# A change to a kernel

A Trainium2 kernel in raw Bass for eight cores. Each change is traced through the code before it is run; then its result is given, and at the end why.

## The inputs

From the reference program:

~~~python
kernel_name = 'mk_sandwich_d1_jaxref_1024_da26eb'
def setup_inputs(seed: int = 0):
    np.random.seed(seed)
    _w = jnp.asarray
    def _L0_attn_setup():
        import jax, jax.numpy as jnp
        import numpy as np
        import math
        EMB = 1024
        HEADS = 16
        W_STD = 0.02
        key = jax.random.key(seed)
        kx, kk, kq, kv, ku = jax.random.split(key, 5)
        b, t, e = (2, 2048, EMB)
        x = jax.random.normal(kx, (b, t, e), dtype=jnp.float32)
        Wk = jax.random.normal(kk, (e, e), dtype=jnp.float32) * W_STD
        Wq = jax.random.normal(kq, (e, e), dtype=jnp.float32) * W_STD
        lim = 1.0 / math.sqrt(e)
        Wv = jax.random.uniform(kv, (e, e), dtype=jnp.float32, minval=-lim, maxval=lim)
        Wu = jax.random.uniform(ku, (e, e), dtype=jnp.float32, minval=-lim, maxval=lim)
        bu = jnp.zeros((e,), dtype=jnp.float32)
        return {'x': x, 'Wk': Wk, 'Wq': Wq, 'Wv': Wv, 'Wu': Wu, 'bu': bu}
    _L0_attn_in = _L0_attn_setup()
    def _L0_ffn_setup():
        import jax, jax.numpy as jnp
        import numpy as np
        R = 64
        key = jax.random.key(seed)
        k1, k2, k3 = jax.random.split(key, 3)
        B, S, D_IN, D_OUT = (8, 4096, 1024, 1024)
        x = jax.random.normal(k1, (B, S, D_IN), dtype=jnp.float32)
        weight = jax.random.normal(k2, (D_OUT, D_IN), dtype=jnp.float32) * (1.0 / np.sqrt(D_IN))
        disha = jax.random.normal(k3, (R, D_OUT), dtype=jnp.float32) * 0.01
        return {'x': x, 'weight': weight, 'disha': disha}
    _L0_ffn_in = _L0_ffn_setup()
    _d = {
        "L0_attn_x": _L0_attn_in["x"],
        "L0_attn_Wk": _L0_attn_in["Wk"],
        "L0_attn_Wq": _L0_attn_in["Wq"],
        "L0_attn_Wv": _L0_attn_in["Wv"],
        "L0_attn_Wu": _L0_attn_in["Wu"],
        "L0_attn_bu": _L0_attn_in["bu"],
        "L0_ffn_weight": _L0_ffn_in["weight"],
        "L0_ffn_disha": _L0_ffn_in["disha"],
    }
    _x0 = _d["L0_attn_x"]
    _d["L0_attn_x"] = jax.random.normal(jax.random.fold_in(jax.random.key(seed), 1), (16, 2048, 1024), dtype=_x0.dtype)
    del _x0
    return _d
~~~

## The kernel

This version passes the check below. Parts that the changes do not touch are left out, as marked.

~~~python
import contextlib
import numpy as np
import ml_dtypes
import concourse.bass as bass
import concourse.mybir as mybir
from concourse.bass_utils import run_bass_kernel_spmd
F32 = mybir.dt.float32
BF16 = mybir.dt.bfloat16
AF = mybir.ActivationFunctionType
ALU = mybir.AluOpType
NB = 2
T = 2048
D = 1024
NTC = 16
NDC = 8
NFC = 8
NW = 4
NUN = NB * NW * NFC
NST = 16
NG = NUN * NST
NGL = NG - NFC * NST
NIT = NB * NTC
QR = 10
EPS = 1e-5
SCALE = 0.125
class Chain:
    def __init__(self, eng, sem):
        self.eng, self.sem, self.n = eng, sem, 0
    def tick(self, inst):
        inst.then_inc(self.sem, 1)
        self.n += 1
    def wait(self):
        self.eng.wait_ge(self.sem, self.n)
class Timetable:
    def __init__(self):
        self.order = []
        self.at = {}
        self.fill = [[] for _ in range(NG)]
        self.head = [[] for _ in range(4)]
        self.tail = []
        self.done = {}
        self.ends = [-9, -9]
        self.due = []
        for n in range(NG // 8 - 1):
            if n % 2 or 8 * n >= NGL:
                self.due.append((8 * n + 10, [("A", n)]))
        for tc in range(NTC):
            self.due.append((self.ln_step(tc) + 12, [("L", tc, 0), ("L", tc, 1)]))
        self.due.sort()
        for c in range(4):
            self.head[c] = [("K", 0, 0, c)]
            if c < 2:
                self.head[c] += [("Q", 0, c, 0)]
            self.head[c] += [("V", 0, 0, 2 * c), ("V", 0, 0, 2 * c + 1)]
            for g in self.head[c]:
                self.enter(g)
        for b in range(NB):
            for w in range(NW):
                self.window(b, w)
        n0 = NIT - 2
# ... lines 61 to 65 left out
    def enter(self, g):
        self.at[g] = len(self.order)
        self.order.append(g)
    @staticmethod
    def step(s):
        if s < NGL:
            u, st = divmod(s, NST)
            return u, st // 8, st % 8
        sub, k = divmod(s - NGL, NST * NFC // 2)
        return NUN - NFC + k // 8, sub, k % 8
    @staticmethod
    def parts(g):
        if g[0] == "gap":
            return g[1]
        if g[0] == "K":
            return NDC - g[2]
        if g[0] == "Q":
            return g[3] + 1
        if g[0] == "A":
            return 2 if 8 * g[1] >= NGL else 4
        if g[0] in ("X", "L"):
            return 4
        return 16 if g[0] == "V" else 8
    @staticmethod
    def weight(g):
        return {"V": 0.5, "X": 0.28, "L": 0.28, "A": 0.28}.get(g[0], 1.0)
    def lay(self, groups, s0, s1):
        def attempt(rate):
            t, ends, due, out = float(s0), list(self.ends), list(self.due), []
            todo = list(groups)
            while todo or (due and due[0][0] < s1):
                if due and due[0][0] <= t:
                    now = due.pop(0)[1]
                elif todo:
                    now = [todo.pop(0)]
                else:
                    t = max(t, due[0][0])
                    continue
                for g in now:
                    if g[0] == "gap":
                        t += g[1]
                        continue
                    t = max(t, ends[-2] + 2)
                    n = self.parts(g)
                    took = max(n * self.weight(g) / rate, 1.0)
                    run = {}
                    for i in range(n):
                        run.setdefault(int(t + i * took / n), []).append(i)
                    out.append((g, run))
                    t += took
                    ends = [ends[-1], max(run)]
            return t, ends, due, out
        lo, hi = 0.5, 40.0
        for _ in range(30):
            mid = (lo + hi) / 2
            if attempt(mid)[0] > s1:
                lo = mid
            else:
                hi = mid
        _, self.ends, self.due, out = attempt(hi)
        for g, run in out:
            self.enter(g)
            for s, i in run.items():
                self.fill[s].append((g, i[0], i[-1] + 1))
            self.done[g] = max(run)
    @staticmethod
    def ln_step(tc):
        return NFC * NST * (1 + tc // 7) + 4 + 18 * (tc % 7)
    def window(self, b, w):
        wi = b * NW + w
        s0 = wi * NFC * NST
        y = [[("Y", (wi - 1) * 4 + t, h) for h in range(2)] for t in range(4)]
        x = [[("X", (wi - 1) * 4 + t, h) for h in range(2)] for t in range(4)]
        f = [[("F", (wi - 1) * 4 + t, h) for h in range(2)] for t in range(4)]
        if w == 0:
            late = [y[0], y[1] + x[0], f[0], y[2] + x[1], f[1], y[3] + x[2], f[2] + x[3],
                    [("gap", 2)] + f[3]]
            for fc in range(NFC):
                g = [("Q", b, 1, 0)] if b and fc == 0 else []
                if fc < 7:
                    g += [("K", b, fc + 1, q) for q in range(4)]
                    g += [("Q", b, 0, fc + 1), ("Q", b, 1, fc + 1)]
                p = fc // 2 + 1
                if p < 4:
                    g += [("V", b, p, 4 * (fc % 2) + i) for i in range(4)]
                if wi:
                    g += late[fc]
                lead = 5 if wi == 0 and fc == 0 else 0
                self.lay(g, s0 + fc * NST + lead, s0 + (fc + 1) * NST - 1)
        elif w < 3:
            q = [("Q", b, w + 1, fc) for fc in range(NFC)]
            self.due += [(s0 + 16 * fc - 15, [q[fc]]) for fc in range(2, NFC)]
            self.due.sort()
            self.lay([q[0], q[1]], s0, s0 + 14)
            gap = ("gap", 2)
            self.lay([*y[0], *y[1], gap, *x[0], gap, *f[0], *y[2], *x[1], gap, *f[1], *y[3], *x[2],
                      gap, *f[2], *x[3], gap, *f[3]], s0 + 15, s0 + 127)
        elif b + 1 < NB:
            gap = ("gap", 2)
            self.lay([], s0, s0 + 14)
            self.lay([*y[0], *y[1], *x[0], gap, *f[0], *y[2], *x[1], gap, *f[1], *y[3], *x[2], gap,
                      *f[2]], s0 + 15, s0 + 94)
            self.lay([*x[3]] + [("K", b + 1, 0, i) for i in range(4)] + [*f[3], ("Q", b + 1, 0, 0)]
                     + [("V", b + 1, 0, i) for i in range(8)], s0 + 94, s0 + 126)
        else:
            gap = ("gap", 2)
            n = NIT - 4
            self.lay([], s0, s0 + 14)
            yl, xl, fl = [[[(k, n + i, h) for h in range(2)] for i in range(2)] for k in "YXF"]
            self.lay([*y[0], *y[1], gap, *x[0], gap, *f[0], *y[2], *x[1], gap, *f[1], *y[3]],
                     s0 + 15, s0 + 73)
            self.lay([*x[2], gap, *f[2], *yl[0], *x[3], gap, *f[3], *yl[1], *xl[0], gap,
                      *fl[0], ("gap", 4), *xl[1], gap, *fl[1]], s0 + 74, s0 + 126)
    def services(self):
        self.dve = [[] for _ in range(NG + len(self.tail) + 1)]
        self.sp = [[] for _ in range(NG + len(self.tail) + 1)]
        self.pool = [[] for _ in range(NG + len(self.tail) + 1)]
        self.wq_order = [(b, w, fc) for b in range(NB) for w in (0, 2, 3) for fc in range(NFC)]
        chain = []
# ... lines 185 to 187 left out
        def put(s, it):
            self.sp[s].append(it)
        def drain(s, upto=None, most=1):
            while chain and (most > 0 or upto in chain):
# ... lines 192 to 200 left out
                elif it[0] == "Lc":
                    if it[1] + 1 < NTC:
                        put(s + 1, ("xl", it[1] + 1))
        def after(g, s):
            if g[0] == "V":
                self.dve[s].append(("ev", g))
                if g[3] == 7 and (g[2] + 2 < 4 or g[1] + 1 < NB):
                    nb, np_ = (g[1], g[2] + 2) if g[2] + 2 < 4 else (g[1] + 1, g[2] - 2)
                    self.pool[s].append(("wv", nb, np_))
            elif g[0] == "K":
                self.dve[s].append(("ev", g))
                if g[3] == 3:
                    nb, nf = (g[1], g[2] + 2) if g[2] + 2 < 8 else (g[1] + 1, g[2] - 6)
                    if nb < NB:
                        self.pool[s].append(("wk", nb, nf))
                        mask.append((s + 6, ("mk", nb, nf)))
            elif g[0] == "Q":
                self.dve[s].append(("ev", g))
                if g[2]:
                    i = self.wq_order.index((g[1], 0 if g[2] == 1 else g[2], g[3])) + 2
                    if i < len(self.wq_order):
                        self.pool[s].append(("wq", i))
                        mask.append((s + 6, ("mq", i)))
            elif g[0] == "Y":
                drain(s, ("Yc", g[1] - 1), 0)
                self.dve[s].append(("ev", g))
                chain.extend([("Ya", g[1])] if g[2] == 0 else
                             [(i, g[1]) for i in ("Yb", "Yc", "Yd", "Ye", "Yf")])
                if g[2] == 1:
                    if (g[1] + 2) // 4 == g[1] // 4 and g[1] + 2 < NIT - 2:
                        put(s + 1 if s < NG else s, ("ao", g[1] + 2))
            elif g[0] == "A":
                self.dve[s].append(("ev", g))
                u, sub, _ = self.step(8 * g[1])
                if not (8 * g[1] >= NGL and sub):
                    put(s + 1 if s < NG else s, ("ob", g[1]))
                if u % NFC == NFC - 1 and not (8 * g[1] >= NGL and sub):
                    n = u // NFC * 4 + (2 * sub if 8 * g[1] >= NGL else 0)
                    put(s + 3 if s < NG else s, ("ao", n))
                    put(s + 3 if s < NG else s, ("ao", n + 1))
            elif g[0] == "X":
                self.dve[s].append(("ev", g))
            elif g[0] == "L":
                self.dve[s].append(("ev", g))
                if g[2] == 1:
                    put(s + 1, ("ls", g[1]))
            else:
                drain(s, ("Fd", g[1] - 1), 0)
                self.dve[s].append(("ev", g))
                chain.extend([("Fa", g[1])] if g[2] == 0 else
                             [("Fb", g[1]), ("Fc", g[1]), ("Fd", g[1])])
        mask = [(0, ("mk", 0, 1)), (0, ("mq", 1)), (7, ("mk", 0, 2)), (7, ("mq", 2))]
        room = 0.0
        self.pool[0] = [("wk", 0, 2), ("wq", 2), ("wv", 0, 2)]
        for s in range(NG):
            u, st = divmod(s, NST)
            wi, fc = divmod(u, NFC)
            k = s - wi * NFC * NST
            if s >= NGL and st % 8 == 7:
                self.dve[s].append(("norm", s // 8))
            elif s < NGL and st == NST - 1:
                self.dve[s] += [("norm", 2 * u), ("norm", 2 * u + 1)]
            if 8 <= s < 72 and s % 4 == 0:
# ... lines 264 to 299 left out
def build_nc():
    tt = Timetable()
    nc = bass.Bass("TRN2", target_bir_lowering=False)
    x_d = nc.dram_tensor("x", [NB, T, D], F32, kind="ExternalInput").ap()
    w_d = {k: nc.dram_tensor(k, [D, D], F32, kind="ExternalInput").ap()
           for k in ("wk", "wq", "wu", "wf")}
    w_d["wv"] = nc.dram_tensor("wv", [512, 2048], F32, kind="ExternalInput").ap()
    bu_d = nc.dram_tensor("bu", [1, D], F32, kind="ExternalInput").ap()
    disha_d = nc.dram_tensor("disha", [64, D], F32, kind="ExternalInput").ap()
    mku_d = nc.dram_tensor("mku", [128, 128], BF16, kind="ExternalInput").ap()
    mkl_d = nc.dram_tensor("mkl", [128, 128], BF16, kind="ExternalInput").ap()
    ln_d = nc.dram_tensor("ln_b", [T, D], BF16).ap()
    o_d = nc.dram_tensor("o_b", [2, D, 512], BF16).ap()
    out_d = nc.dram_tensor("out", [NB, T, D], F32, kind="ExternalOutput").ap()
    es = contextlib.ExitStack()
    def sb(name, shape, dt):
        return es.enter_context(nc.sbuf_tensor(name, shape, dt))
    def pst(name, n):
        return es.enter_context(nc.psum_tensor(name, [128, n], F32))
    def sem(name):
        return es.enter_context(nc.semaphore(name))
    kfm = sb("kfm", [128, NFC * T], BF16)
    vp = sb("vp", [128, NTC * 16 * 65], BF16)
    lnxt = sb("lnxt", [128, NDC * T], BF16)
    qf = sb("qf", [128, QR * 512], BF16)
    wut = sb("wut", [128, NDC * D], BF16)
    wft = sb("wft", [128, NDC * D], BF16)
    wkb = [sb(f"wkb{j}", [128, D], BF16) for j in range(2)]
    wqb = [sb(f"wqb{j}", [128, D], BF16) for j in range(2)]
    wvb = [sb(f"wvb{j}", [128, NDC * 256], BF16) for j in range(2)]
    pt = [sb(f"pt{j}", [128, 1024], BF16) for j in range(4)]
    ob = [sb(f"ob{j}", [128, 512], BF16) for j in range(2)]
    aot = [sb(f"aot{j}", [128, D], BF16) for j in range(2)]
    xt = [sb(f"xt{j}", [128, D], F32) for j in range(3)]
    yt = sb("yt", [128, D], F32)
    xt.append(yt)
    obt = [sb(f"obt{j}", [128, 512], BF16) for j in range(2)]
    lnt = sb("lnt", [128, D], BF16)
    ft = sb("ft", [128, D], F32)
    lnb = [sb(f"lnb{j}", [128, D], BF16) for j in range(3)]
    lnx2 = sb("lnx2", [128, D], BF16)
# ... lines 341 to 346 left out
    def fam(pfx):
        t = sb(pfx, [128, 2 * 18], F32)
        return [dict(st=t[:, 18 * j:18 * j + 12], mv=t[:, 18 * j + 12:18 * j + 14],
                     mean=t[:, 18 * j + 12:18 * j + 13], var=t[:, 18 * j + 13:18 * j + 14],
                     rstd=t[:, 18 * j + 14:18 * j + 15], nb=t[:, 18 * j + 15:18 * j + 16],
                     ve=t[:, 18 * j + 16:18 * j + 17], nm=t[:, 18 * j + 17:18 * j + 18])
                for j in range(2)]
# ... lines 354 to 356 left out
    psF = [pst("psF0", 512), pst("psF1", 512)]
    lnp = [lnb[0], lnb[1], lnb[2], lnx2]
    d2 = aot[0]
    ld_mask, ld_bu, ld_disha = sem("ld_mask"), sem("ld_bu"), sem("ld_disha")
    ld_wk = [sem(f"ld_wk{j}") for j in range(2)]
    ld_wq = [sem(f"ld_wq{j}") for j in range(2)]
    ld_wv = [sem(f"ld_wv{j}") for j in range(2)]
    ld_wu, ld_wf = sem("ld_wu"), sem("ld_wf")
    m_wk, m_wq, d2_rdy, weff = sem("m_wk"), sem("m_wq"), sem("d2_rdy"), sem("weff")
    ld_x = [sem(f"ld_x{j}") for j in range(4)]
    ln1_st, ln1a, ln1b = sem("ln1_st"), sem("ln1a"), sem("ln1b")
    idn_v, tr_mm, tr_ev = sem("idn_v"), sem("tr_mm"), sem("tr_ev")
    st_ln = sem("st_ln")
    ln_ld1 = sem("ln_ld1")
    ones_v = sem("ones_v")
    s_mm, p_exp, av_mm, nrm = sem("s_mm"), sem("p_exp"), sem("av_mm"), sem("nrm")
    f_mm, f_ev = sem("f_mm"), sem("f_ev")
    st_ob = [sem(f"st_ob{j}") for j in range(2)]
# ... lines 375 to 382 left out
    def sync_program(e):
        def lnx_dst(tc):
            return lnxt[:].rearrange("p (dc t) -> p dc t", dc=NDC)[:, :, tc * 128:(tc + 1) * 128]
# ... lines 386 to 397 left out
        for s in range(NG + len(tt.tail) + 1):
            for it in tt.sp[s]:
                if it[0] == "ao":
# ... lines 401 to 404 left out
                    if n >= 2:
                        e.wait_ge(f_mm, tt.at[("Y", n - 2, 1)] + 1)
                    done = 64 * (wi + 1) if wi < NB * NW - 1 else 64 * (wi + 1 + t // 2)
                    e.wait_ge(st_ob[0], done)
# ... lines 409 to 412 left out
                elif it[0] == "ob":
# ... lines 414 to 417 left out
                    q0, nq = (2 * sub, 2) if 8 * n >= NGL else (0, 4)
                    e.wait_ge(f_ev, tt.at[("A", n)] + 1)
                    if fc == 0 and wi >= 2:
                        e.wait_ge(f_mm, tt.at[("Y", (wi - 2) * 4 + 3, 1)] + 1)
                    e.dma_start(o_d[wi % 2, fc * 128:(fc + 1) * 128, q0 * 128:(q0 + nq) * 128],
                                obt[k % 2][:, 0:nq * 128]).then_inc(st_ob[k % 2], 16)
# ... lines 424 to 428 left out
                elif it[0] == "ls":
                    tc = it[1]
                    e.wait_ge(f_ev, tt.at[("L", tc, 1)] + 1)
                    e.dma_start(ln_d[tc * 128:(tc + 1) * 128, :], lnt[:]).then_inc(st_ln, 16)
                elif it[0] == "xo":
                    n = it[1]
                    if n < 2:
                        e.wait_ge(ln1a, NTC)
                    else:
                        e.wait_ge(st_out[n % 2], 16 * (n // 2))
                    e.dma_start(xt[n % 2][:], x_d[n // NTC, (n % NTC) * 128:(n % NTC + 1) * 128, :]
                                ).then_inc(ld_x[n % 2], 16)
                elif it[0] == "xl":
                    tc = it[1]
                    if tc == 0:
                        e.wait_ge(ln1a, NTC)
                    else:
                        e.wait_ge(ln1b, tc)
                    e.dma_start(xt[2][:], x_d[1, tc * 128:(tc + 1) * 128, :]).then_inc(ld_x[2], 16)
                else:
                    tc = it[1]
                    e.wait_ge(st_ln, 16 * (tc + 1))
                    if tc == 0:
                        e.wait_ge(f_mm, tt.at[("Q", 0, 3, 7)] + 1)
                    e.dma_start(lnx_dst(tc), ln_d[tc * 128:(tc + 1) * 128, :]
                                .rearrange("p (dc t) -> p dc t", dc=NDC)).then_inc(ln_ld1, 16)
        for j in range(2):
            e.wait_ge(st_out[j], 16 * NIT // 2)
    def pe_program(e):
        def s_step(s):
# ... lines 459 to 461 left out
            if u == 0:
                e.wait_ge(f_ev, max(tt.at[("Q", 0, 0, 0)], tt.at[("K", 0, 0, s // 4)]) + 1)
            elif s % NST == 0 or (s >= NGL and sub == 0 and j == 0):
                e.wait_ge(f_ev, max(tt.at[("Q", b, w, fc)], tt.at[("K", b, fc, 3)]) + 1)
            if s >= 2:
                e.wait_ge(p_exp, s - 1)
# ... lines 468 to 476 left out
            for i in range(2):
# ... lines 478 to 481 left out
                m = e.matmul(ps[:, 512 + i * 256:512 + (i + 1) * 256], kfm[64:128, k0:k0 + 128],
                             qf[64:128, q0:q0 + 256], start=(i == 0), stop=True,
                             tile_position=(64, 0), skip_group_check=True)
            m.then_inc(s_mm, 1)
        def av_unit(s):
            u, kc = divmod(s, NST)
            b, w, fc = u // 32, (u // 8) % 4, u % 8
            p = pt[s % 4]
            if s == 0:
                e.wait_ge(ones_v, 1)
            if u == 0:
                e.wait_ge(f_ev, tt.at[("V", 0, 0, kc // 2)] + 1)
            elif kc == 0 and w == 0 and fc % 2 == 0:
                e.wait_ge(f_ev, tt.at[("V", b, fc // 2, 7)] + 1)
            e.wait_ge(p_exp, s + 1)
            for h in range(2):
                if kc == 0 and u:
                    e.wait_ge(nrm, 2 * u - 1 + h)
                v0 = (kc * 16 + fc * 2 + h) * 65
                for qb in range(4):
                    m = e.matmul(psO[h][:, qb * 66:qb * 66 + 65],
                                 p[:, h * 512 + qb * 128:h * 512 + (qb + 1) * 128],
                                 vp[:, v0:v0 + 65], start=(kc == 0 and qb == 0),
                                 stop=(kc == NTC - 1), skip_group_check=True)
            m.then_inc(av_mm, 1)
        def av_step(s):
            if s < NGL:
# ... lines 509 to 517 left out
            for i in range(2):
                kc = 2 * j + i
                for h in range(2):
                    for qb in range(2):
                        v0 = (kc * 16 + fc * 2 + h) * 65
                        c0 = (h * 2 + qb) * 66
                        m = e.matmul(ps[:, c0:c0 + 65],
# ... lines 525 to 528 left out
                                     skip_group_check=True)
            m.then_inc(av_mm, 1)
        def ln_wait(b, c):
            if b == 0:
                e.wait_ge(tr_ev, 8 * (c + 1))
            else:
                e.wait_ge(ln_ld1, 64 * (c + 1))
        def group(g, lo, hi):
            gi = tt.at[g]
            ps = psF[gi % 2]
            if lo == 0 and gi >= 2:
                e.wait_ge(f_ev, gi - 1)
            if g[0] == "K":
                _, b, fc, q = g
                if lo == 0:
                    e.wait_ge(m_wk, b * NFC + fc + 1)
                    if fc == 0:
                        ln_wait(b, q)
                for i in range(lo, hi):
                    dc = fc + i
# ... lines 549 to 551 left out
            elif g[0] == "Q":
                _, b, w, fc = g
                qi = tt.wq_order.index((b, 0 if w == 1 else w, fc))
                if lo == 0:
                    e.wait_ge(m_wq, qi + 1)
                    if fc == 0 and w < 2:
                        ln_wait(b, w)
                for i in range(lo, hi):
                    m = e.matmul(ps[:, :], wqb[qi % 2][:, i * 128:(i + 1) * 128],
                                 lnxt[:, i * T + w * 512:i * T + (w + 1) * 512],
                                 start=(i == 0), stop=(i == fc))
            elif g[0] == "V":
                _, b, p, tp = g
                if lo == 0:
                    e.wait_ge(ld_wv[p % 2], 16 * (b * 2 + p // 2 + 1))
                    if p == 0:
                        ln_wait(b, tp // 2)
                for i in range(lo, hi):
                    k, dc = divmod(i, NDC)
                    t0 = dc * T + (2 * tp + k) * 128
                    m = e.matmul(ps[:, k * 256:(k + 1) * 256], lnxt[:, t0:t0 + 128],
                                 wvb[p % 2][:, dc * 256:(dc + 1) * 256],
                                 start=(i == 0), stop=(dc == NDC - 1), skip_group_check=True)
            elif g[0] == "A":
                n = g[1]
                u, sub, _ = tt.step(8 * n)
                q0 = 2 * sub if 8 * n >= NGL else 0
                e.wait_ge(nrm, n + 1)
                for i in range(lo, hi):
                    m = e.matmul(ps[:, i * 128:(i + 1) * 128],
                                 ob[u % 2][:, (q0 + i) * 128:(q0 + i + 1) * 128], idn[:],
                                 start=(i == 0), stop=True, skip_group_check=True)
            elif g[0] in ("X", "L"):
# ... lines 585 to 588 left out
                for i in range(lo, hi):
                    dc = 4 * half + i
                    m = e.matmul(ps[:, i * 128:(i + 1) * 128], src[:, dc * 128:(dc + 1) * 128],
                                 idn[:], start=(i == 0), stop=True, skip_group_check=True)
            elif g[0] == "Y":
                _, n, half = g
                src, q0 = aot[n % 2], 0
                if n >= NIT - 2:
                    src, q0 = wvb[0], (n % 2) * D
                    if lo == 0:
                        e.wait_ge(f_ev, tt.at[("A", NG // 8 - 1)] + 1)
                elif lo == 0:
                    e.wait_ge(ld_ao[n % 2], 16 * (n // 2 + 1))
                    e.wait_ge(ld_wu, 128)
                for i in range(lo, hi):
                    m = e.matmul(ps[:, :], src[:, q0 + i * 128:q0 + (i + 1) * 128],
                                 wut[:, i * D + half * 512:i * D + (half + 1) * 512],
                                 start=(i == 0), stop=(i == NDC - 1))
            else:
                _, n, half = g
                if lo == 0:
                    e.wait_ge(f_ev, tt.at[("X", n, 1)] + 1)
                    e.wait_ge(weff, 8)
                for i in range(lo, hi):
# ... lines 613 to 615 left out
            if hi == tt.parts(g):
                m.then_inc(f_mm, 1)
        def turn(tc):
            for h in range(2):
# ... lines 620 to 634 left out
        for i, g in enumerate(first):
# ... lines 636 to 638 left out
            if i in (4, 8):
                s_step(i // 2 - 2)
                s_step(i // 2 - 1)
        e.wait_ge(tr_ev, 2 * NTC)
        def paired(s):
            return s // (NFC * NST) % NW == 0
        def fill(s):
            for g, lo, hi in tt.fill[s]:
                group(g, lo, hi)
# ... lines 648 to 692 left out
    def act_program(e):
        def normalise(tc):
            e.wait_ge(ln1_st, tc + 1)
            if tc >= 4:
                e.wait_ge(tr_mm, 2 * (tc - 3))
            f = fam1[tc % 2]
            e.activation(lnp[tc % 4][:], xt[tc % 4][:], AF.Identity, bias=f["nb"],
                         scale=f["rstd"]).then_inc(ln1a, 1)
        def turned(tc):
            for h in range(2):
                e.wait_ge(tr_mm, 2 * tc + h + 1)
                dst = lnxt[:].rearrange("p (dc t) -> p dc t", dc=NDC)
                e.activation(dst[:, 4 * h:4 * h + 4, tc * 128:(tc + 1) * 128],
                             psO[h][:, :].rearrange("p (dc t) -> p dc t", dc=4), AF.Copy
                             ).then_inc(tr_ev, 1)
        def exp(s):
            e.wait_ge(s_mm, s + 1)
            if s >= 4:
                e.wait_ge(av_mm, s - 3)
            e.activation(pt[s % 4][:, :], psS[s % 2][:, :], AF.Exp, scale=SCALE
                         ).then_inc(p_exp, 1)
# ... lines 714 to 728 left out
    def dve_program(e):
        own = Chain(e, dve_own)
        def stats(f, src):
            e.bn_stats(f["st"][:, 0:6], src[:, 0:512])
            own.tick(e.bn_stats(f["st"][:, 6:12], src[:, 512:1024]))
        def moments(f):
            own.wait()
            own.tick(e.bn_aggr(f["mv"], f["st"]))
            own.wait()
            e.tensor_scalar(f["ve"], f["var"], EPS, None, ALU.add).then_inc(v_rdy, 1)
        def evict(g):
            gi = tt.at[g]
            ps = psF[gi % 2]
            e.wait_ge(f_mm, gi + 1)
            if g[0] == "K":
                _, b, fc, q = g
                if b:
                    e.wait_ge(s_mm, ((b * NW - 1) * NFC + fc + 1) * NST)
                op = e.tensor_copy(kfm[:, fc * T + q * 512:fc * T + (q + 1) * 512], ps[:, :])
            elif g[0] == "Q":
                _, b, w, fc = g
                u = (b * NW + w) * NFC + fc
                if u >= QR:
                    e.wait_ge(s_mm, (u - QR + 1) * NST)
                op = e.tensor_copy(qf[:, (u % QR) * 512:(u % QR + 1) * 512], ps[:, :])
            elif g[0] == "V":
                _, b, p, tp = g
                if b:
                    e.wait_ge(av_mm, ((b * NW - 1) * NFC + 2 * p + 2) * NST)
                op = e.tensor_copy(
                    vp[:].rearrange("p (tc g c) -> p tc g c", tc=NTC, g=16)
                    [:, 2 * tp:2 * tp + 2, 4 * p:4 * p + 4, 0:64],
                    ps[:, :].rearrange("p (tc g c) -> p tc g c", tc=2, g=4))
            elif g[0] == "A":
                k = a_order.index(g[1])
                w = 128 * tt.parts(g)
                u, sub, _ = tt.step(8 * g[1])
                if 8 * g[1] >= NGL and sub:
                    fc = u % NFC
                    op = e.tensor_copy(wvb[0][:].rearrange("p (t c) -> p t c", t=2)
                                       [:, :, fc * 128:(fc + 1) * 128],
                                       ps[:, 0:w].rearrange("p (t c) -> p t c", t=2))
                else:
                    if k >= 2:
                        e.wait_ge(st_ob[k % 2], 16 * (k // 2))
                    op = e.tensor_copy(obt[k % 2][:, 0:w], ps[:, 0:w])
            elif g[0] == "X":
                _, n, h = g
                if n and h == 0:
                    e.wait_ge(f_mm, tt.at[("F", n - 1, 1)] + 1)
                elif n == 0 and h == 0:
                    e.wait_ge(tr_mm, 2 * NTC)
                op = e.tensor_copy(lnx2[:, h * 512:(h + 1) * 512], ps[:, :])
            elif g[0] == "L":
# ... lines 783 to 786 left out
            elif g[0] == "Y":
# ... lines 788 to 790 left out
                elif h == 0:
                    e.wait_ge(ln1a, NTC)
                op = e.tensor_tensor(yt[:, h * 512:(h + 1) * 512], ps[:, :],
                                     bub[:, h * 512:(h + 1) * 512], ALU.add)
            else:
# ... lines 796 to 798 left out
                op = e.tensor_copy(ft[:, h * 512:(h + 1) * 512], ps[:, :])
            op.then_inc(f_ev, 1)
        def norm(n):
            u, sub, _ = tt.step(8 * n)
            ps, j = psO[n % 2], n % 2
            if 8 * n < NGL:
                o3 = ps[:, 0:264].rearrange("p (qb c) -> p qb c", qb=4)
                e.wait_ge(av_mm, (u + 1) * NST)
                own.tick(e.reciprocal(rct[j][:], o3[:, :, 64]))
                own.wait()
                if u >= 2 and j == 0:
                    e.wait_ge(f_mm, tt.at[("A", 2 * (u - 2) + 1)] + 1)
                e.tensor_tensor(ob[u % 2][:].rearrange("p (qb h s) -> p qb h s", qb=4, h=2)
                                [:, :, j, :], o3[:, :, 0:64],
# ... lines 813 to 815 left out
            o4 = ps[:, 0:264].rearrange("p (h qb c) -> p h qb c", h=2, qb=2)
            e.wait_ge(av_mm, (n + 1) * 8)
            own.tick(e.reciprocal(rct[j][:].rearrange("p (h qb) -> p h qb", h=2),
                                  o4[:, :, :, 64]))
            own.wait()
            if n - 2 >= NGL // 8:
                e.wait_ge(f_mm, tt.at[("A", n - 2)] + 1)
            else:
                e.wait_ge(f_mm, tt.at[("A", 2 * (u - 2) + 1)] + 1)
            e.tensor_tensor(ob[u % 2][:, sub * 256:(sub + 1) * 256].rearrange(
                                "p (qb h s) -> p h qb s", qb=2, h=2),
# ... lines 827 to 829 left out
        def mask_wk(b, fc):
            n = b * NFC + fc
            e.wait_ge(ld_wk[n % 2], 16 * (n // 2 + 1))
            e.tensor_mul(wkb[n % 2][:, 0:128], wkb[n % 2][:, 0:128], mkl[:]).then_inc(m_wk, 1)
        def mask_wq(i):
            fc = tt.wq_order[i][2]
            e.wait_ge(ld_wq[i % 2], 16 * (i // 2 + 1))
            c = wqb[i % 2][:, fc * 128:(fc + 1) * 128]
            e.tensor_mul(c, c, mku[:]).then_inc(m_wq, 1)
        def ln1_head(tc):
            f = fam1[tc % 2]
            e.wait_ge(ld_x[tc % 4], 16 * (tc // 4 + 1))
            if tc >= 2:
                e.wait_ge(ln1a, tc - 1)
            stats(f, xt[tc % 4])
            moments(f)
            e.tensor_scalar(f["nm"], f["mean"], -1.0, None, ALU.mult).then_inc(v_rdy, 1)
# ... lines 847 to 865 left out
        for s in range(NG + len(tt.tail) + 1):
            for it in tt.dve[s]:
# ... lines 868 to 882 left out
                elif it[0] == "La":
                    tc = it[1]
                    e.wait_ge(ld_x[2], 64 + 16 * (tc + 1))
                    if tc == 0:
                        e.wait_ge(ln1a, NTC)
                    e.bn_stats(fam1[tc % 2]["st"][:, 0:6], xt[2][:, 0:512])
                elif it[0] == "Lb":
# ... lines 890 to 892 left out
                elif it[0] == "Lc":
# ... lines 894 to 896 left out
                    if tc < 2:
                        e.wait_ge(tr_mm, 2 * NTC)
                    else:
                        e.wait_ge(f_mm, tt.at[("L", tc - 2, 1)] + 1)
                    e.tensor_scalar(lnb[tc % 2][:], xt[2][:], f["mean"], f["rstd"],
                                    ALU.subtract, ALU.mult).then_inc(ln1b, 1)
                elif it[0] == "Ya":
                    n = it[1]
                    e.wait_ge(f_ev, tt.at[("Y", n, 0)] + 1)
                    e.bn_stats(famy[n % 2]["st"][:, 0:6], yt[:, 0:512])
                elif it[0] == "Yb":
                    n = it[1]
                    f = famy[n % 2]
                    e.wait_ge(f_ev, tt.at[("Y", n, 1)] + 1)
                    own.tick(e.bn_stats(f["st"][:, 6:12], yt[:, 512:1024]))
                    moments(f)
# ... lines 913 to 916 left out
                    e.tensor_scalar(f["nb"], f["mean"], f["rstd"], -1.0, ALU.mult, ALU.mult)
# ... lines 918 to 929 left out
                elif it[0] == "Yf":
# ... lines 931 to 935 left out
                    elif n:
                        e.wait_ge(f_mm, tt.at[("X", n - 1, 1)] + 1)
                    else:
                        e.wait_ge(tr_mm, 2 * NTC)
                    e.tensor_scalar(lnb[2][:], xt[n % 2][:], f["mean"], f["rstd"],
                                    ALU.subtract, ALU.mult).then_inc(ln2_b, 1)
# ... lines 942 to 951 left out
                    own.tick(e.tensor_scalar(f["nb"], f["mean"], f["rstd"],
                                             famy[n % 2]["nb"], ALU.mult, ALU.subtract))
                    own.wait()
                    own.tick(e.tensor_scalar(x[:], x[:], f["nb"], None, ALU.subtract))
# ... lines 956 to 958 left out
                elif it[0] == "Fa":
                    n = it[1]
                    e.wait_ge(f_ev, tt.at[("F", n, 0)] + 1)
                    e.bn_stats(famf[n % 2]["st"][:, 0:6], ft[:, 0:512])
                elif it[0] == "Fb":
                    n = it[1]
                    f = famf[n % 2]
                    e.wait_ge(f_ev, tt.at[("F", n, 1)] + 1)
                    own.tick(e.bn_stats(f["st"][:, 6:12], ft[:, 512:1024]))
                    moments(f)
# ... lines 969 to 972 left out
                    own.tick(e.tensor_scalar(f["nb"], f["mean"], f["rstd"],
                                             famy[n % 2]["nb"], ALU.mult, ALU.subtract))
                    own.wait()
                    own.tick(e.tensor_scalar(x[:], x[:], f["nb"], None, ALU.subtract))
# ... lines 977 to 982 left out
    def pool_program(e):
        def load_wk(b, fc):
            n = b * NFC + fc
            if n >= 2:
                pb, pf = divmod(n - 2, NFC)
                e.wait_ge(f_mm, tt.at[("K", pb, pf, 3)] + 1)
            e.dma_start(wkb[n % 2][:, 0:(NDC - fc) * 128],
                        w_d["wk"][fc * 128:(fc + 1) * 128, fc * 128:D]).then_inc(ld_wk[n % 2], 16)
        def load_wq(i):
            fc = tt.wq_order[i][2]
            if i >= 2:
                pb, pw, pf = tt.wq_order[i - 2]
                e.wait_ge(f_mm, tt.at[("Q", pb, 1 if pw == 0 else pw, pf)] + 1)
            e.dma_start(wqb[i % 2][:, 0:(fc + 1) * 128],
                        w_d["wq"][fc * 128:(fc + 1) * 128, 0:(fc + 1) * 128]
                        ).then_inc(ld_wq[i % 2], 16)
        def load_wv(b, p):
            n = b * 4 + p
            if n >= 2:
                e.wait_ge(f_mm, tt.at[("V", (n - 2) // 4, (n - 2) % 4, 7)] + 1)
            e.dma_start(wvb[n % 2][:], w_d["wv"][p * 128:(p + 1) * 128, :]
                        ).then_inc(ld_wv[n % 2], 16)
        own = Chain(e, pool_own)
        own.tick(e.memset(mhalf[:], -0.5))
        own.wait()
        for tc in range(NTC):
            f = fam1[tc % 2]
            e.wait_ge(v_rdy, 2 * tc + 2)
            if tc >= 2:
                e.wait_ge(ln1a, tc - 1)
            own.tick(e.tensor_tensor(f["rstd"], f["ve"], mhalf[:], ALU.pow))
            own.wait()
            e.tensor_tensor(f["nb"], f["nm"], f["rstd"], ALU.mult).then_inc(ln1_st, 1)
            if tc in (1, 9):
                load_wk(0, tc // 8)
                load_wq(tc // 8)
            if tc in (3, 11):
                load_wv(0, tc // 8)
        for s in range(NG + len(tt.tail) + 1):
            for it in tt.pool[s]:
                if it[0] == "wk":
                    load_wk(it[1], it[2])
                elif it[0] == "wq":
                    load_wq(it[1])
                elif it[0] == "wv":
                    load_wv(it[1], it[2])
                elif it[0] in ("wu", "wf"):
                    k, i = it
# ... lines 1031 to 1034 left out
                else:
                    k = tt.rs_at[(it[1], it[2])]
                    f = {"Lb": fam1, "Yb": famy, "Ye": famx, "Fb": famf, "Ta": famf}[it[1]][it[2] % 2]
                    e.wait_ge(v_rdy, 2 * NTC + k + 1)
                    e.tensor_tensor(f["rstd"], f["ve"], mhalf[:], ALU.pow).then_inc(r_rdy, 1)
    with es, nc.Block() as block:
# ... lines 1041 to 1046 left out
_NC_CACHE = None
def kernel(L0_attn_x, L0_attn_Wk, L0_attn_Wq, L0_attn_Wv, L0_attn_Wu,
           L0_attn_bu, L0_ffn_weight, L0_ffn_disha):
    global _NC_CACHE
    x = np.ascontiguousarray(np.asarray(L0_attn_x, dtype=np.float32))
    wk = np.asarray(L0_attn_Wk, dtype=np.float32).reshape(8, 128, 8, 128)
    wk = np.ascontiguousarray(wk.transpose(0, 3, 2, 1)).reshape(D, D)
    wq = np.asarray(L0_attn_Wq, dtype=np.float32).reshape(8, 128, 8, 128)
    wq = np.ascontiguousarray(wq.transpose(0, 3, 2, 1)).reshape(D, D)
    wv = np.asarray(L0_attn_Wv, dtype=np.float32).reshape(4, 256, 8, 128)
    wv = np.ascontiguousarray(wv.transpose(0, 3, 2, 1)).reshape(512, 2048)
    wu = np.ascontiguousarray(np.asarray(L0_attn_Wu, dtype=np.float32).T)
    bu = np.ascontiguousarray(np.asarray(L0_attn_bu, dtype=np.float32)).reshape(1, D)
    wf = np.ascontiguousarray(np.asarray(L0_ffn_weight, dtype=np.float32).T)
    dh = np.ascontiguousarray(np.asarray(L0_ffn_disha, dtype=np.float32))
    mku = np.triu(np.ones((128, 128), dtype=np.float32)).astype(ml_dtypes.bfloat16)
    mkl = np.tril(np.ones((128, 128), dtype=np.float32)).astype(ml_dtypes.bfloat16)
    if _NC_CACHE is None:
        _NC_CACHE = build_nc()
# ... lines 1066 to 1076 left out
~~~

## The check

Each version is built for the chip and then run in the instruction-level simulator with its race detector on. The run must end, and the outputs must be finite and agree with the reference within bounds. A version can fail by a data race, a semaphore race, a deadlock, NaN or inf, wrong values, a read of memory that it has not written, or a refusal by the build. The simulator fills memory that was never written with NaN and refuses most reads of bytes that still belong to an earlier tile.

## Change 1, to the kernel above

~~~diff
--- before.py
+++ after.py
@@ -21,6 +21,7 @@
 NGL = NG - NFC * NST
 NIT = NB * NTC
 QR = 10
+NVH = 10
 EPS = 1e-5
 SCALE = 0.125
 class Chain:
@@ -40,7 +41,7 @@
         self.tail = []
         self.done = {}
         self.ends = [-9, -9]
-        self.due = []
+        self.due, self.rest = [], []
         for n in range(NG // 8 - 1):
             if n % 2 or 8 * n >= NGL:
                 self.due.append((8 * n + 10, [("A", n)]))
@@ -51,7 +52,7 @@
             self.head[c] = [("K", 0, 0, c)]
             if c < 2:
                 self.head[c] += [("Q", 0, c, 0)]
-            self.head[c] += [("V", 0, 0, 2 * c), ("V", 0, 0, 2 * c + 1)]
+            self.head[c] += [("V", 0, 0, 4 * c + i) for i in range(4) if 4 * c + i < NVH]
             for g in self.head[c]:
                 self.enter(g)
         for b in range(NB):
@@ -85,10 +86,10 @@
             return 2 if 8 * g[1] >= NGL else 4
         if g[0] in ("X", "L"):
             return 4
-        return 16 if g[0] == "V" else 8
+        return 8
     @staticmethod
     def weight(g):
-        return {"V": 0.5, "X": 0.28, "L": 0.28, "A": 0.28}.get(g[0], 1.0)
+        return {"X": 0.28, "L": 0.28, "A": 0.28}.get(g[0], 1.0)
     def lay(self, groups, s0, s1):
         def attempt(rate):
             t, ends, due, out = float(s0), list(self.ends), list(self.due), []
@@ -137,40 +138,45 @@
         y = [[("Y", (wi - 1) * 4 + t, h) for h in range(2)] for t in range(4)]
         x = [[("X", (wi - 1) * 4 + t, h) for h in range(2)] for t in range(4)]
         f = [[("F", (wi - 1) * 4 + t, h) for h in range(2)] for t in range(4)]
+        rest, self.rest = self.rest, []
+        if wi and w and wi < NB * NW - 1:
+            self.rest = f.pop()
         if w == 0:
             late = [y[0], y[1] + x[0], f[0], y[2] + x[1], f[1], y[3] + x[2], f[2] + x[3],
                     [("gap", 2)] + f[3]]
             for fc in range(NFC):
-                g = [("Q", b, 1, 0)] if b and fc == 0 else []
+                g = [("Q", b, 1, 0), *rest] if b and fc == 0 else []
+                if wi == 0 and fc == 0:
+                    g += [("V", 0, 0, tc) for tc in range(NVH, NTC)]
                 if fc < 7:
                     g += [("K", b, fc + 1, q) for q in range(4)]
                     g += [("Q", b, 0, fc + 1), ("Q", b, 1, fc + 1)]
-                p = fc // 2 + 1
-                if p < 4:
-                    g += [("V", b, p, 4 * (fc % 2) + i) for i in range(4)]
+                if 1 <= fc < 4:
+                    g += [("V", b, 1, tc) for tc in range(NTC) if tc % 3 == fc - 1]
                 if wi:
                     g += late[fc]
-                lead = 5 if wi == 0 and fc == 0 else 0
+                lead = 2 if wi == 0 and fc == 0 else 0
                 self.lay(g, s0 + fc * NST + lead, s0 + (fc + 1) * NST - 1)
         elif w < 3:
             q = [("Q", b, w + 1, fc) for fc in range(NFC)]
             self.due += [(s0 + 16 * fc - 15, [q[fc]]) for fc in range(2, NFC)]
             self.due.sort()
-            self.lay([q[0], q[1]], s0, s0 + 14)
+            self.lay([q[0], q[1], *rest], s0, s0 + 14)
             gap = ("gap", 2)
             self.lay([*y[0], *y[1], gap, *x[0], gap, *f[0], *y[2], *x[1], gap, *f[1], *y[3], *x[2],
-                      gap, *f[2], *x[3], gap, *f[3]], s0 + 15, s0 + 127)
+                      gap, *f[2], *x[3]], s0 + 15, s0 + 127)
         elif b + 1 < NB:
             gap = ("gap", 2)
-            self.lay([], s0, s0 + 14)
-            self.lay([*y[0], *y[1], *x[0], gap, *f[0], *y[2], *x[1], gap, *f[1], *y[3], *x[2], gap,
-                      *f[2]], s0 + 15, s0 + 94)
-            self.lay([*x[3]] + [("K", b + 1, 0, i) for i in range(4)] + [*f[3], ("Q", b + 1, 0, 0)]
-                     + [("V", b + 1, 0, i) for i in range(8)], s0 + 94, s0 + 126)
+            self.lay(rest, s0, s0 + 14)
+            self.lay([*y[0], *y[1], gap, *x[0], gap, *f[0], *y[2], *x[1]], s0 + 15, s0 + 62)
+            v = [("V", b + 1, 0, tc) for tc in range(NTC)]
+            k = [("K", b + 1, 0, q) for q in range(4)]
+            self.lay([*v[0:3], *f[1], *v[3:5], *y[3], *v[5:7], *x[2], *k[0:2], *f[2], *x[3], *v[7:12],
+                      *k[2:4], *v[12:16], ("Q", b + 1, 0, 0)], s0 + 65, s0 + 126)
         else:
             gap = ("gap", 2)
             n = NIT - 4
-            self.lay([], s0, s0 + 14)
+            self.lay(rest, s0, s0 + 14)
             yl, xl, fl = [[[(k, n + i, h) for h in range(2)] for i in range(2)] for k in "YXF"]
             self.lay([*y[0], *y[1], gap, *x[0], gap, *f[0], *y[2], *x[1], gap, *f[1], *y[3]],
                      s0 + 15, s0 + 73)
@@ -204,9 +210,8 @@
         def after(g, s):
             if g[0] == "V":
                 self.dve[s].append(("ev", g))
-                if g[3] == 7 and (g[2] + 2 < 4 or g[1] + 1 < NB):
-                    nb, np_ = (g[1], g[2] + 2) if g[2] + 2 < 4 else (g[1] + 1, g[2] - 2)
-                    self.pool[s].append(("wv", nb, np_))
+                if g[3] == NTC - 1 and (g[2] == 0 or g[1] + 1 < NB):
+                    self.pool[s].append(("wv", g[1] + g[2], 1 - g[2]))
             elif g[0] == "K":
                 self.dve[s].append(("ev", g))
                 if g[3] == 3:
@@ -251,7 +256,7 @@
                              [("Fb", g[1]), ("Fc", g[1]), ("Fd", g[1])])
         mask = [(0, ("mk", 0, 1)), (0, ("mq", 1)), (7, ("mk", 0, 2)), (7, ("mq", 2))]
         room = 0.0
-        self.pool[0] = [("wk", 0, 2), ("wq", 2), ("wv", 0, 2)]
+        self.pool[0] = [("wk", 0, 2), ("wq", 2)]
         for s in range(NG):
             u, st = divmod(s, NST)
             wi, fc = divmod(u, NFC)
@@ -303,7 +308,7 @@
     x_d = nc.dram_tensor("x", [NB, T, D], F32, kind="ExternalInput").ap()
     w_d = {k: nc.dram_tensor(k, [D, D], F32, kind="ExternalInput").ap()
            for k in ("wk", "wq", "wu", "wf")}
-    w_d["wv"] = nc.dram_tensor("wv", [512, 2048], F32, kind="ExternalInput").ap()
+    w_d["wv"] = nc.dram_tensor("wv", [256, 4096], F32, kind="ExternalInput").ap()
     bu_d = nc.dram_tensor("bu", [1, D], F32, kind="ExternalInput").ap()
     disha_d = nc.dram_tensor("disha", [64, D], F32, kind="ExternalInput").ap()
     mku_d = nc.dram_tensor("mku", [128, 128], BF16, kind="ExternalInput").ap()
@@ -326,7 +331,7 @@
     wft = sb("wft", [128, NDC * D], BF16)
     wkb = [sb(f"wkb{j}", [128, D], BF16) for j in range(2)]
     wqb = [sb(f"wqb{j}", [128, D], BF16) for j in range(2)]
-    wvb = [sb(f"wvb{j}", [128, NDC * 256], BF16) for j in range(2)]
+    wvb = sb("wvb", [128, NDC * 512], BF16)
     pt = [sb(f"pt{j}", [128, 1024], BF16) for j in range(4)]
     ob = [sb(f"ob{j}", [128, 512], BF16) for j in range(2)]
     aot = [sb(f"aot{j}", [128, D], BF16) for j in range(2)]
@@ -360,7 +365,7 @@
     ld_mask, ld_bu, ld_disha = sem("ld_mask"), sem("ld_bu"), sem("ld_disha")
     ld_wk = [sem(f"ld_wk{j}") for j in range(2)]
     ld_wq = [sem(f"ld_wq{j}") for j in range(2)]
-    ld_wv = [sem(f"ld_wv{j}") for j in range(2)]
+    ld_wv = sem("ld_wv")
     ld_wu, ld_wf = sem("ld_wu"), sem("ld_wf")
     m_wk, m_wq, d2_rdy, weff = sem("m_wk"), sem("m_wq"), sem("d2_rdy"), sem("weff")
     ld_x = [sem(f"ld_x{j}") for j in range(4)]
@@ -490,9 +495,9 @@
             if s == 0:
                 e.wait_ge(ones_v, 1)
             if u == 0:
-                e.wait_ge(f_ev, tt.at[("V", 0, 0, kc // 2)] + 1)
-            elif kc == 0 and w == 0 and fc % 2 == 0:
-                e.wait_ge(f_ev, tt.at[("V", b, fc // 2, 7)] + 1)
+                e.wait_ge(f_ev, tt.at[("V", 0, 0, kc)] + 1)
+            elif kc == 0 and w == 0 and fc % 4 == 0:
+                e.wait_ge(f_ev, tt.at[("V", b, fc // 4, NTC - 1)] + 1)
             e.wait_ge(p_exp, s + 1)
             for h in range(2):
                 if kc == 0 and u:
@@ -561,17 +566,14 @@
                                  lnxt[:, i * T + w * 512:i * T + (w + 1) * 512],
                                  start=(i == 0), stop=(i == fc))
             elif g[0] == "V":
-                _, b, p, tp = g
+                _, b, p, tc = g
                 if lo == 0:
-                    e.wait_ge(ld_wv[p % 2], 16 * (b * 2 + p // 2 + 1))
+                    e.wait_ge(ld_wv, 32 * (b * 2 + p + 1))
                     if p == 0:
-                        ln_wait(b, tp // 2)
+                        ln_wait(b, tc // 4)
                 for i in range(lo, hi):
-                    k, dc = divmod(i, NDC)
-                    t0 = dc * T + (2 * tp + k) * 128
-                    m = e.matmul(ps[:, k * 256:(k + 1) * 256], lnxt[:, t0:t0 + 128],
-                                 wvb[p % 2][:, dc * 256:(dc + 1) * 256],
-                                 start=(i == 0), stop=(dc == NDC - 1), skip_group_check=True)
+                    m = e.matmul(ps[:, :], lnxt[:, i * T + tc * 128:i * T + (tc + 1) * 128],
+                                 wvb[:, i * 512:(i + 1) * 512], start=(i == 0), stop=(i == NDC - 1))
             elif g[0] == "A":
                 n = g[1]
                 u, sub, _ = tt.step(8 * n)
@@ -594,7 +596,7 @@
                 _, n, half = g
                 src, q0 = aot[n % 2], 0
                 if n >= NIT - 2:
-                    src, q0 = wvb[0], (n % 2) * D
+                    src, q0 = wvb, (n % 2) * D
                     if lo == 0:
                         e.wait_ge(f_ev, tt.at[("A", NG // 8 - 1)] + 1)
                 elif lo == 0:
@@ -752,20 +754,20 @@
                     e.wait_ge(s_mm, (u - QR + 1) * NST)
                 op = e.tensor_copy(qf[:, (u % QR) * 512:(u % QR + 1) * 512], ps[:, :])
             elif g[0] == "V":
-                _, b, p, tp = g
+                _, b, p, tc = g
                 if b:
-                    e.wait_ge(av_mm, ((b * NW - 1) * NFC + 2 * p + 2) * NST)
+                    e.wait_ge(av_mm, ((b * NW - 1) * NFC + 4 * p + 4) * NST)
                 op = e.tensor_copy(
                     vp[:].rearrange("p (tc g c) -> p tc g c", tc=NTC, g=16)
-                    [:, 2 * tp:2 * tp + 2, 4 * p:4 * p + 4, 0:64],
-                    ps[:, :].rearrange("p (tc g c) -> p tc g c", tc=2, g=4))
+                    [:, tc, 8 * p:8 * p + 8, 0:64],
+                    ps[:, :].rearrange("p (g c) -> p g c", g=8))
             elif g[0] == "A":
                 k = a_order.index(g[1])
                 w = 128 * tt.parts(g)
                 u, sub, _ = tt.step(8 * g[1])
                 if 8 * g[1] >= NGL and sub:
                     fc = u % NFC
-                    op = e.tensor_copy(wvb[0][:].rearrange("p (t c) -> p t c", t=2)
+                    op = e.tensor_copy(wvb[:, 0:2 * D].rearrange("p (t c) -> p t c", t=2)
                                        [:, :, fc * 128:(fc + 1) * 128],
                                        ps[:, 0:w].rearrange("p (t c) -> p t c", t=2))
                 else:
@@ -997,11 +999,13 @@
                         w_d["wq"][fc * 128:(fc + 1) * 128, 0:(fc + 1) * 128]
                         ).then_inc(ld_wq[i % 2], 16)
         def load_wv(b, p):
-            n = b * 4 + p
-            if n >= 2:
-                e.wait_ge(f_mm, tt.at[("V", (n - 2) // 4, (n - 2) % 4, 7)] + 1)
-            e.dma_start(wvb[n % 2][:], w_d["wv"][p * 128:(p + 1) * 128, :]
-                        ).then_inc(ld_wv[n % 2], 16)
+            n = b * 2 + p
+            if n:
+                e.wait_ge(f_mm, tt.at[("V", (n - 1) // 2, (n - 1) % 2, NTC - 1)] + 1)
+            for k in range(2):
+                e.dma_start(wvb[:, k * 2048:(k + 1) * 2048],
+                            w_d["wv"][p * 128:(p + 1) * 128, k * 2048:(k + 1) * 2048]
+                            ).then_inc(ld_wv, 16)
         own = Chain(e, pool_own)
         own.tick(e.memset(mhalf[:], -0.5))
         own.wait()
@@ -1016,8 +1020,8 @@
             if tc in (1, 9):
                 load_wk(0, tc // 8)
                 load_wq(tc // 8)
-            if tc in (3, 11):
-                load_wv(0, tc // 8)
+            if tc == 3:
+                load_wv(0, 0)
         for s in range(NG + len(tt.tail) + 1):
             for it in tt.pool[s]:
                 if it[0] == "wk":
@@ -1053,8 +1057,8 @@
     wk = np.ascontiguousarray(wk.transpose(0, 3, 2, 1)).reshape(D, D)
     wq = np.asarray(L0_attn_Wq, dtype=np.float32).reshape(8, 128, 8, 128)
     wq = np.ascontiguousarray(wq.transpose(0, 3, 2, 1)).reshape(D, D)
-    wv = np.asarray(L0_attn_Wv, dtype=np.float32).reshape(4, 256, 8, 128)
-    wv = np.ascontiguousarray(wv.transpose(0, 3, 2, 1)).reshape(512, 2048)
+    wv = np.asarray(L0_attn_Wv, dtype=np.float32).reshape(2, 512, 8, 128)
+    wv = np.ascontiguousarray(wv.transpose(0, 3, 2, 1)).reshape(256, 4096)
     wu = np.ascontiguousarray(np.asarray(L0_attn_Wu, dtype=np.float32).T)
     bu = np.ascontiguousarray(np.asarray(L0_attn_bu, dtype=np.float32)).reshape(1, D)
     wf = np.ascontiguousarray(np.asarray(L0_ffn_weight, dtype=np.float32).T)
~~~

### Trace

1. The hunks, in order.
- `NVH = 10`; `self.rest`: a constant of the timetable, and a list that carries groups to the next window.
- Head: `("V", 0, 0, 4 * c + i)` for tc below 10. `parts` gives 8 for V, `weight` gives 1.0.
- `window`: the last F pair moves to the next window through `rest`; V has p in 0..1 and tc in 0..15; the p = 1 groups are split over fc 1..3 by `tc % 3 == fc - 1`; window 3 is laid anew.
- `after`: the next load of wv hangs on `g[3] == NTC - 1`. `pool[0]` loses its wv item.
- `wv` in DRAM becomes [256, 4096]; `wvb` becomes one [128, 4096] buffer; `ld_wv` becomes one semaphore.
- `av_unit` waits, V matmuls, Y source, V and A evictions, `load_wv`, the early Pool load and the host layout follow.

2. Space and layout. Old `wvb`: 2 × 2048 columns of bf16. New: 4096 columns, the same 8 KiB per partition. On the host, `reshape(2, 512, 8, 128)` with `transpose(0, 3, 2, 1)` gives (2, 128, 8, 512), so row p*128 + partition holds column dc*512 + j. The matmul reads `wvb[:, i * 512:(i + 1) * 512]` for dc = i. This agrees.

3. V matmul. The output is [128, 512] F32, 2 KiB, one bank, which the Trainium skill's PSUM page gives as the limit for a matmul. `start=(i == 0)` clears the bank once and the other seven accumulate. The eviction reads `"p (g c) -> p g c"` with g = 8 into `[:, tc, 8 * p:8 * p + 8, 0:64]`: 512 elements on each side. Legal.

4. Does the single `ld_wv` count properly? Each load is two DMAs of 16. The waits are 32*(b*2 + p + 1): 32, 64, 96, 128. Load n waits for a V group of load n-1, and that group followed its own wait on 32*n. So the earlier increments are complete before new ones begin, and each wait asks for a full total. No ambiguous count.

5. Order of the p = 0 groups of b = 0. Head: c = 0 gives tc 0..3, c = 1 gives 4..7, c = 2 gives 8 and 9, c = 3 none. Window 0, fc 0 adds 10..15. The last in order is tc 15. `after` on it puts `("wv", 0, 1)`, and `load_wv(0, 1)` has n = 1 and waits for `f_mm` of V(0, 0, 15). All sixteen groups that read the p = 0 weights precede it on the PE, and MATMULs complete in program order. This overwrite is ordered.

6. Order of the p = 1 groups. `[("V", b, 1, tc) for tc in range(NTC) if tc % 3 == fc - 1]`:
- fc 1: remainder 0, tc 0, 3, 6, 9, 12, 15;
- fc 2: remainder 1, tc 1, 4, 7, 10, 13;
- fc 3: remainder 2, tc 2, 5, 8, 11, 14.
tc 15 falls in fc 1, as 15 = 5 × 3. So the group that `g[3] == NTC - 1` names is the sixth of sixteen; ten follow it.

7. What hangs on V(0, 1, 15)? In `after`, g[2] = 1 and g[1] + 1 = 1 < NB, so `self.pool[s].append(("wv", 1, 0))` at a step in fc 1, at most about step 30. `load_wv(1, 0)`: n = 2, so `e.wait_ge(f_mm, tt.at[("V", 0, 1, NTC - 1)] + 1)`, and then two DMAs write `wvb[:, 0:2048]` and `wvb[:, 2048:4096]` with the p = 0 weights.
Is any other wait in that path? `load_wv` has only this one, and the Pool items before it in the list concern earlier steps. Nothing printed makes the Pool queue wait for V(0, 1, 14).

8. Do the ten later groups hold off the DMA, or the DMA them? V(0, 1, 1) waits for `ld_wv` at 32*(0 + 1 + 1) = 64, already met by load 1; load 2 takes the count towards 96 and is not looked at. Its other waits are `f_ev` for its PSUM bank, which order it after DVE evictions and not against the DMA. So the matmuls of V(0, 1, 1), ..., V(0, 1, 14) in fc 2 and fc 3 read `wvb` while, or after, the Pool's DMA rewrites the same bytes. There is now one buffer, so load 2 lands exactly on what they read. Engines order only by semaphores, and none joins this write to these reads.

9. Consequence for the numbers: head groups 8..15 of those ten token blocks would be projected with the rows of Wv for groups 0..7, finite but wrong. The unordered access itself comes first.

10. The other use of tc 15. `elif kc == 0 and w == 0 and fc % 4 == 0` waits at fc 4 for `f_ev` of V(b, 1, 15), again the sixth of sixteen. V(0, 1, 14) is evicted in fc 3, before step 63. Is its write ordered with the AV read? `nrm` at 2u - 1 follows norms placed on the DVE at step 63, after those evictions in that queue. So the wait is weaker than meant, though another wait may cover it.

11. Window 3: V(1, 0, 0) is laid from s0 + 65 = 449, and its eviction waits for `av_mm` at (24 + 4)*16 = 448. `norm(54)` is at DVE step 447 and waits for the same 448, so the eviction adds no new stall in the queue. For b = 1, `("wv", 1, 1)` hangs on V(1, 0, 15), and v[12:16] is last in that list: ordered. No load follows b = 1's p = 1 groups, so the misplaced tc 15 harms no weights there.

12. Tail: A evictions write `wvb[:, 0:2 * D]`, long after the V groups of window 4, and Y reads it after the `f_ev` wait on the last A. In bounds, same use as before.

13. Weighing. The build finds legal shapes, and no wait cycle shows. The certain fault is that `load_wv(1, 0)` is released by the sixth of sixteen groups and overwrites the only `wvb` with no order against the ten groups still to read it. The race detector should stop there, ahead of the wrong values. The left-out parts of `services` and `pool_program` could add order only by chance. The forecast is a data race on `wvb`.

Verdict before the run: it fails with a data race (chance of passing: 3 in 100).

### Result

The version failed with a data race.

~~~text
RaceCondition: Single-core race (core 0)
READ(wvb) without proper synchronization with prior op WRITE(wvb) that updates ld_wv to 80, but this READ only waited on ld_wv >= 64. The prior op is SDMA packets on SWDGE queue 0 (qPoolDynamic) engines 0,1,2,3,4,5,6,7,8,9,10,11,12,13,14,15 (#20 on engine 0).
Prior Instruction I-23634 :  PL DMACopy out=[dt.bfloat16@wvb_set:[[4096, 128], [1, 2048]]] in=[dt.float32@wv_set:[[4096, 128], [1, 2048]]] queue=qPoolDynamic mode=Copy oob_is_err=True cce_op=AluOpType.bypass single_packet=False ant_dge_precooked=False  update:S[ld_wv]+=16
Current Instruction I-1171 :  PE Matmult out=[dt.float32@psF0_set:[[512, 128], [1, 512]]] in=[dt.bfloat16@wvb_set:[[4096, 128], [1, 512]], dt.bfloat16@lnxt_set+128:[[16384, 128], [1, 128]]] start_tensor_calc=True stop_tensor_calc=False tile_size=(128, 128) tile_position=(0, 0) 
~~~

## Trying a fix

Steps 6 to 8 found it. The WRITE takes `ld_wv` to 80 = 5 × 16, the first half of `load_wv(1, 0)`; the READ, with `lnxt` at +128, `wvb` at 0 and a wait on 64, is V(0, 1, 1), i = 0. A repair must issue tc 15 last; the split by `tc % 3` does this once rotated.

~~~diff
--- before.py
+++ after.py
@@ -153,5 +153,5 @@
                     g += [("Q", b, 0, fc + 1), ("Q", b, 1, fc + 1)]
                 if 1 <= fc < 4:
-                    g += [("V", b, 1, tc) for tc in range(NTC) if tc % 3 == fc - 1]
+                    g += [("V", b, 1, tc) for tc in range(NTC) if tc % 3 == fc % 3]
                 if wi:
                     g += late[fc]
~~~

The p = 1 groups now run as 1, 4, ..., 13 in fc 1, 2, 5, ..., 14 in fc 2 and 0, 3, ..., 15 in fc 3. The sixteenth is tc 15, so its `f_mm` count covers every read before the reload, and its `f_ev` count covers every eviction before the AV of fc 4. Space and totals stay. The risk is a fault further on that the race hid, in the relaid window 3 or the carried F groups; it looks small. Chance of passing: 84 in 100.

The patched version passed the check.

The run confirms the patched version under the simulator, not on a chip. It does not separate the `f_mm` order for the reload from the `f_ev` order at fc 4, since one line mends both. The patch cures the fault: the reload now waits for all sixteen readers. It gives up only the early reload, now in fc 3. Naming tc 14 in `after`, `load_wv` and `av_unit` for p = 1 would be another place (not run), so the try's sentence that a repair must issue tc 15 last is too strong: where nothing else orders the later readers, the group named must be the last one issued or come after it.

## Why change 1 failed

Where nothing else orders the later readers, a release keyed to one group protects a shared buffer only if that group is the last reader issued or comes after it, on an engine that completes its reads in order. The rule follows from the code and the message, and the Trainium skill's architecture page says engines synchronize only through semaphores. Before the change, `4 * (fc % 2) + i` laid the V groups in ascending order, so `g[3] == 7` was last; there were also two buffers. On a chip, matmuls could read the wrong weights (not run).

The trace in hindsight. Steps 6 to 8 decided it, and they hold. The 64 is the total in step 8, and 80 is one DMA past it on the way to step 8's 96. Step 11 misreads one detail: `v[12:16]` is not last in its list, since `("Q", b + 1, 0, 0)` follows; it is last among the V groups, so its ordering stands. Step 10's weaker wait at fc 4 is a doubt that the runs do not settle; it leaned on eviction steps set in partly left-out `services`. The patched version does not have it, since tc 15 is now evicted last. Step 9's wrong values were not seen, as the run stopped at the race.

To carry over. When a change reorders a set of groups, list the new order and check that every wait or release that stands for the whole set by one index, here `NTC - 1`, still names the last group issued. Check this first where double buffers are merged into one.
